# A change to a kernel

A Trainium2 kernel in Tile. Each change is traced through the code before it is run; then its result is given, and at the end why.

## The inputs

From the reference program:

~~~python
kernel_name = 'mk_xattn_seq_d2_seqx_r4_f3f353'
~~~

The reference program's inputs, by name, type and shape:

~~~text
x: float32 [8, 100, 512]
ctx_2048: float32 [8, 361, 512]
L0_xattn_w_q: float32 [512, 512]
L0_xattn_w_k: float32 [512, 512]
L0_xattn_w_v: float32 [512, 512]
L0_xattn_w_o: float32 [512, 512]
L0_xattn_alpha: float32 []
L1_xattn_ln1_scale: float32 [512]
L1_xattn_ln1_offset: float32 [512]
L1_xattn_wq1: float32 [512, 2048]
L1_xattn_bq1: float32 [2048]
L1_xattn_wk1: float32 [512, 2048]
L1_xattn_bk1: float32 [2048]
L1_xattn_wv1: float32 [512, 2048]
L1_xattn_bv1: float32 [2048]
L1_xattn_wo1: float32 [2048, 512]
L1_xattn_bo1: float32 [512]
L1_xattn_bias_k1: float32 [1, 1, 16, 128]
L1_xattn_bias_v1: float32 [1, 1, 16, 128]
L1_xattn_ln2_scale: float32 [512]
L1_xattn_ln2_offset: float32 [512]
L1_xattn_wq2: float32 [512, 2048]
L1_xattn_bq2: float32 [2048]
L1_xattn_wk2: float32 [512, 2048]
L1_xattn_bk2: float32 [2048]
L1_xattn_wv2: float32 [512, 2048]
L1_xattn_bv2: float32 [2048]
L1_xattn_wo2: float32 [2048, 512]
L1_xattn_bo2: float32 [512]
L1_xattn_bias_k2: float32 [1, 1, 16, 128]
L1_xattn_bias_v2: float32 [1, 1, 16, 128]
L1_xattn_ln_mlp_scale: float32 [512]
L1_xattn_ln_mlp_offset: float32 [512]
L1_xattn_w_fc1: float32 [512, 2048]
L1_xattn_b_fc1: float32 [2048]
L1_xattn_w_fc2: float32 [2048, 512]
L1_xattn_b_fc2: float32 [512]
~~~

## The kernel

This version passes the check below. Parts that the changes do not touch are left out, as marked.

~~~python
import math
from contextlib import ExitStack
import concourse.bass as bass
import concourse.tile as tile
from concourse import mybir
from concourse.masks import make_identity
from concourse._compat import with_exitstack
F32 = mybir.dt.float32
AF = mybir.ActivationFunctionType
ALU = mybir.AluOpType
AX = mybir.AxisListType
PSUM = bass.MemoryType.PSUM
DRAM = bass.MemoryType.DRAM
B, L, S, D = 8, 100, 361, 512
H, K, F = 16, 128, 2048
P = 128
DT = D // P
S1 = S + 1
TS = S - 2 * P
QB = 2
NQ = QB * L
R = H * L
NG = 3
HEADS = ((0, 6), (6, 12), (12, 16))
ROWS = ((0, 576), (576, 1088), (1088, 1600))
PAIRS = ((64, 320), (576, 832), (1088, 1344))
WHOLE = ((0, 5), (5, 10), (10, 16))
LONE = 64
GWIDTH = 576
KH = 181
B11, B21, B22, T1, T2, T3, T4 = range(7)
A11, A12, A22, A13, A23, A33, M1, M2, M3, M4 = range(10)
LN_EPS = 1e-5
W_SLOTS, V_SLOTS, C_SLOTS, P_SLOTS = 6, 2, 2, 3
TURN_BEHIND = 30
QD = 32
class Ring:
    def __init__(self, pool, shape, tag, slots, fill):
        self.pool, self.shape, self.tag, self.slots, self.fill = pool, shape, tag, slots, fill
        self.order, self.left, self.tiles, self.next = [], {}, {}, 0
    def plan(self, key):
        if key not in self.left:
            self.order.append(key)
            self.left[key] = 0
        self.left[key] += 1
    def issue(self):
        while self.next < len(self.order):
            if self.next >= self.slots and self.left[self.order[self.next - self.slots]]:
                return
            key = self.order[self.next]
            name = "_".join(map(str, key))
            self.tiles[key] = self.pool.tile(self.shape, F32, tag=self.tag, name=name)
            self.fill(key, self.tiles[key])
            self.next += 1
    def used(self, key):
        self.left[key] -= 1
        if not self.left[key]:
            del self.tiles[key]
@with_exitstack
def two_cross_attentions(ctx: ExitStack, tc: tile.TileContext, a: dict, out: bass.AP):
    nc = tc.nc
    const = ctx.enter_context(tc.tile_pool(name="const", bufs=1))
    wpool = ctx.enter_context(tc.tile_pool(name="w", bufs=W_SLOTS))
    vpool = ctx.enter_context(tc.tile_pool(name="v", bufs=V_SLOTS))
    cpool = ctx.enter_context(tc.tile_pool(name="c", bufs=C_SLOTS))
    work = ctx.enter_context(tc.tile_pool(name="work", bufs=2))
    small = ctx.enter_context(tc.tile_pool(name="small", bufs=6))
    dram = ctx.enter_context(tc.tile_pool(name="scratch", bufs=1, space=DRAM))
    ps_s = ps_t = ps_mm = ctx.enter_context(tc.tile_pool(name="ps", bufs=8, space=PSUM))
    def psum(pool, shape, name):
        return pool.tile(shape, F32, tag=pool.name, name=name)
    cTd = [dram.tile([P, 7 * 2 * KH], F32, tag=f"cTd{b}", name=f"cTd{b}") for b in range(B)]
    cxd = [dram.tile([P, 10 * P], F32, tag=f"cxd{b}", name=f"cxd{b}") for b in range(B)]
    xd = [dram.tile([L, D], F32, tag=f"xd{b}", name=f"xd{b}") for b in range(B)]
    wod = {}
    for l in range(2):
        for cp in range(2):
            wod[l, cp] = dram.tile([P, 4, 8, P], F32, tag=f"wod{l}_{cp}", name=f"wod{l}_{cp}")
    wkd = {}
    for l in range(2):
        for p in range(H // 2):
            wkd[l, p] = dram.tile([P, 2 * D], F32, tag=f"wkd{l}_{p}", name=f"wkd{l}_{p}")
    sbd, pbd = {}, {}
    for l in range(2):
        for b in range(B):
            sbd[l, b] = dram.tile([1, R], F32, tag=f"sbd{l}_{b}", name=f"sbd{l}_{b}")
            pbd[l, b] = dram.tile([1, R], F32, tag=f"pbd{l}_{b}", name=f"pbd{l}_{b}")
    def rows_of(ap):
        return ap.rearrange("(c p) n -> p c n", p=P)
    def fill_w(key, t):
        if key[0] != "wqe" or key[1]:
            load_w(nc.sync, key, t)
    def load_w(queue, key, t):
# ... lines 94 to 111 left out
        elif kind == "wo":
            l, _, cp, block = key[1:]
            if block[0] == "S":
                nc.sync.dma_start(out=t.rearrange("p (h n) -> p h n", h=8), in_=wod[l, cp][:, S_PLACE[block]])
                return
            c, half = cp + 2 * (block == "A22"), int(block[2]) - 1
            src = a[f"L1_xattn_wo{l + 1}"][half * 1024 : (half + 1) * 1024, c * P : (c + 1) * P]
            src = src.rearrange("(h p) n -> p h n", p=P)
        elif kind == "f1":
            src = rows_of(a["L1_xattn_w_fc1"][:, key[2] * 256 : (key[2] + 1) * 256])
        elif kind == "f2":
            c, half = key[2:]
            src = a["L1_xattn_w_fc2"][half * 1024 : (half + 1) * 1024, c * P : (c + 1) * P]
            src = src.rearrange("(h p) n -> p h n", p=P)
        else:
            return
        return queue.dma_start(out=t.rearrange("p (c n) -> p c n", c=src.shape[1]), in_=src)
    def fill_ctx0(key, t):
        src = a["ctx_2048"][key[2]]
        t = t[:, : 3 * D].rearrange("p (k n) -> p k n", k=3)
        nc.sync.dma_start(out=t[:, :2, :], in_=src[: 2 * P].rearrange("(c p) n -> p c n", p=P))
        nc.sync.dma_start(out=t[:TS, 2, :], in_=src[2 * P :])
    def fill_ctx(key, t):
        if key[1] < 0:
            return fill_ctx0(key, t)
        src = a["ctx_2048"][key[2]]
        t = t.rearrange("p (m u n) -> p m u n", m=2, n=P)
        nc.sync.dma_start(out=t[:, :, A11, :], in_=src[:P].rearrange("p (m n) -> p m n", m=2)[:, :, :P])
        nc.sync.dma_start(
            out=t[:, :, A12:A13, :], in_=src[P : 2 * P].rearrange("p (m u n) -> p m u n", m=2, n=P)
        )
        nc.sync.dma_start(
            out=t[:TS, :, A13:A33, :], in_=src[2 * P :].rearrange("p (m u n) -> p m u n", m=2, n=P)
        )
        d = cxd[key[2]].rearrange("p (m u n) -> p m u n", m=2, n=P)
        nc.sync.dma_start(out=t[:, :, M1:, :], in_=d[:, :, 1:, :])
        nc.sync.dma_start(out=t[:TS, :, A33, :], in_=d[:TS, :, 0, :])
    def fill_cT(key, t):
        if key[1] >= 0:
            nc.sync.dma_start(out=t.rearrange("p u c s -> p (u c s)"), in_=cTd[key[2]])
    rings = {
        "ctx": Ring(cpool, [P, 20 * P], "ctx", C_SLOTS, fill_ctx),
        "ctx0": Ring(work, [P, 9 * GWIDTH // 2], "pT", 2, fill_ctx0),
        "cT": Ring(cpool, [P, 7, 2, KH], "cT", C_SLOTS, fill_cT),
        "w": Ring(wpool, [P, 1024], "w", W_SLOTS, fill_w),
        "v": Ring(vpool, [P, 1024], "v", V_SLOTS, fill_w),
    }
    def w4(key):
        return rings["w"].tiles[key].rearrange("p (c n) -> p c n", c=DT)
    def w8(key):
        return rings["w"].tiles[key].rearrange("p (h n) -> p h n", h=8)
    def w2(key):
        return rings["w"].tiles[key].rearrange("p (h n) -> p h n", h=2)
    units = []
    def unit(fn, *keys):
        return fn, keys
    def emit():
        for _, keys in units:
            for ring, key in keys:
                rings[ring].plan(key)
        for ring in rings.values():
            ring.issue()
        for fn, keys in units:
            fn()
            for ring, key in keys:
                rings[ring].used(key)
                rings[ring].issue()
    Z = const.tile([P, DT, QB, R], F32, tag="Z", name="Z")
    zf = Z.rearrange("p c b r -> p (c b r)")
    def carve(i):
        return zf[:, i * 2048 : (i + 1) * 2048].rearrange("p (c n) -> p c n", c=DT)
    wq0, wk0, wqk, wv0, wo0, woT = (carve(i) for i in range(6))
    qT0 = zf[:, :3200].rearrange("p (c n) -> p c n", c=DT)
    wvo = carve(2)
    O = const.tile([P, 2, 2, 8, NQ], F32, tag="O", name="O")
    of = O.rearrange("p i j h t -> p (i j h t)")
    x0 = []
    for tag, n in (("y", 3), ("pb", 2), ("h", 1), ("h", 1), ("hT", 1)):
        bufs = {} if tag == "h" else {"bufs": 1}
        t = work.tile([P, n * D], F32, tag=tag, name=f"x_{len(x0)}", **bufs)
        x0 += [t[:L, i * D : (i + 1) * D] for i in range(n)]
    for c in range(DT):
        rows = slice(c * P, (c + 1) * P)
        nc.sync.dma_start(out=wq0[:, c, :], in_=a["L0_xattn_w_q"][rows])
        nc.scalar.dma_start(out=wk0[:, c, :], in_=a["L0_xattn_w_k"][rows])
    for b in range(B):
        (nc.sync, nc.scalar)[b % 2].dma_start(out=x0[b], in_=a["x"][b])
    ident = const.tile([P, P], F32, tag="ident", name="ident")
    make_identity(nc, ident)
    alpha = const.tile([P, 1], F32, tag="alpha", name="alpha")
    nc.gpsimd.dma_start(out=alpha, in_=a["L0_xattn_alpha"].partition_broadcast(P))
    VA = ("bq1", "bk1", "bias_k1", "bv1", "bias_v1", "b_fc1")
    VC = ("bq2", "bk2", "bias_k2", "bv2", "bias_v2")
    VB = ("ln1_scale", "ln1_offset", "ln2_scale", "ln2_offset", "ln_mlp_scale", "ln_mlp_offset")
    VB += ("bo1", "bo2", "b_fc2")
    def rows_tile(names, n, i):
        t = zf[: len(names) * n, 12288 + i * P : 12288 + (i + 1) * P]
        for i, v in enumerate(names):
            v = a["L1_xattn_" + v]
            v = v.rearrange("o t h k -> (o t h) k") if len(v.shape) == 4 else v.rearrange("(h k) -> h k", k=P)
            nc.gpsimd.dma_start(out=t[i * n : (i + 1) * n, :], in_=v)
        return t
    rows_a = rows_tile(VA, H, 0)
    rows_c = rows_tile(VC, H, 1)
    rows_b = rows_tile(VB, DT, 2)
    vecs = const.tile([P, len(VA) + len(VC), H], F32, tag="vecs", name="vecs")
    vec_b = const.tile([P, len(VB), DT], F32, tag="vec_b", name="vec_b")
    vec = {v: vecs[:, i, :] for i, v in enumerate(VA + VC)}
    dv = const.tile([P, 2, H], F32, tag="dv", name="dv")
    dq = const.tile([P, 2, H], F32, tag="dq", name="dq")
    ones = const.tile([P, 1], F32, tag="ones", name="ones")
    nc.gpsimd.memset(ones, 1.0)
    bqs = const.tile([P, 2, H], F32, tag="bqs", name="bqs")
    E = const.tile([P, 2, DT, H], F32, tag="E", name="E")
    e0 = const.tile([H, 2], F32, tag="e0", name="e0")
    half = const.tile([L, 1], F32, tag="half", name="half")
    nc.gpsimd.memset(half, -0.5)
    mv = const.tile([L, B, 2], F32, tag="mv", name="mv")
    rstd = const.tile([L, B], F32, tag="rstd", name="rstd")
    pp = [const.tile([P, 2, 3 * P], F32, tag=f"p{i}", name=f"p{i}") for i in range(P_SLOTS)]
    for t in pp:
        nc.gpsimd.memset(t[:, :, S:], 0.0)
    def vectors():
        for names, t, n, dst in (
            (VA, rows_a, H, vecs[:, : len(VA), :]),
            (VC, rows_c, H, vecs[:, len(VA) :, :]),
            (VB, rows_b, DT, vec_b),
        ):
            m = len(names) * n
            pv = psum(ps_mm, [P, m], "pv")
            nc.tensor.transpose(pv, t, ident[:m, :m])
            nc.vector.tensor_copy(dst.rearrange("p n h -> p (n h)"), pv)
        for l in range(2):
            n = l + 1
            nc.vector.tensor_scalar(bqs[:, l, :], vec[f"bq{n}"], 1.0 / math.sqrt(K), None, ALU.mult)
            nc.vector.tensor_tensor(dv[:, l, :], vec[f"bias_v{n}"], vec[f"bv{n}"], ALU.subtract)
            nc.vector.tensor_tensor(dq[:, l, :], vec[f"bias_k{n}"], vec[f"bk{n}"], ALU.subtract)
            nc.vector.tensor_tensor(dq[:, l, :], dq[:, l, :], vec[f"bq{n}"], ALU.mult)
            pe = psum(ps_mm, [H, 1], f"pe{l}")
            nc.tensor.matmul(pe, dq[:, l, :], ones, start=True, stop=True)
            nc.vector.tensor_scalar(e0[:, l : l + 1], pe, 1.0 / math.sqrt(K), None, ALU.mult)
    count = [0]
    evacs = [0]
    def evacuate(dst, src):
        evacs[0] += 1
        if evacs[0] % 2:
            nc.vector.tensor_copy(dst, src)
        else:
            nc.scalar.copy(dst, src)
    def bias_score(p, rows, nsb):
        nc.gpsimd.tensor_copy(p[:rows, S:S1], nsb)
    def exps(name, p, sc, rows, n, nsb):
        nm = small.tile([P, 1], F32, tag="nm", name=f"nm_{name}")
        den = small.tile([P, 1], F32, tag="den", name=f"den_{name}")
        nc.vector.tensor_scalar(
            p[:rows, :S], sc[:rows, :S], -1.0, nsb, ALU.mult, ALU.min, accum_out=nm[:rows]
        )
        nc.scalar.activation(
            p[:rows, :n], p[:rows, :n], AF.Exp, bias=nm[:rows], scale=-1.0, accum_out=den[:rows]
        )
        return den
    def normalise(name, p, den, rows, n):
        rden = small.tile([P, 1], F32, tag="rden", name=f"rden_{name}")
        nc.vector.reciprocal(rden[:rows], den[:rows])
        nc.scalar.mul(p[:rows, :n], p[:rows, :n], rden[:rows])
    def transposed(name, p, rows, dst):
        pt = psum(ps_t, [P, 3, P], f"ppt_{name}")
        for k in range(3):
            nc.tensor.transpose(pt[:, k, :rows], p[:rows, k * P : (k + 1) * P], ident[:rows, :rows])
        evacuate(dst, pt[:, :, :rows])
    def turned(p, dst, tiles, rows, quarter):
        keys = slice(quarter * QD, (quarter + 1) * QD)
        src = p[:, :tiles, :].rearrange("p m (k j b) -> p m k j b", k=3, b=QD)
        dst = dst.rearrange("p k (m i a) -> p m k i a", m=tiles, a=QD)
        with tc.high_priority(offset=-TURN_BEHIND):
            for i in range(rows // QD):
                nc.vector.transpose(dst[keys, :, :, i, :], src[i * QD : (i + 1) * QD, :, :, quarter, :])
    xs, loads = {}, [0]
    def load_rows(b, src=None, tag="h"):
        xs[b] = work.tile([L, D], F32, tag=tag, name=f"xr_{b}_{loads[0]}")
        loads[0] += 1
        nc.sync.dma_start(out=xs[b], in_=xd[b] if src is None else src)
    def keep_rows(b):
        st = small.tile([L, 6], F32, tag="stats", name=f"stats_{b}")
        nc.vector.bn_stats(st, xs[b])
        nc.sync.dma_start(out=xd[b], in_=xs.pop(b))
        nc.vector.bn_aggr(mv[:, b, :], st)
        var = small.tile([L, 1], F32, tag="var", name=f"var_{b}")
        nc.vector.tensor_scalar(var, mv[:, b, 1:2], LN_EPS, None, ALU.add)
        nc.gpsimd.tensor_tensor(rstd[:, b : b + 1], var, half, ALU.pow)
    xT = of[:, : DT * B * L].rearrange("p (c n) -> p c n", c=DT)
    q0s = xT[:, :2, :]
    def first():
        nc.scalar.dma_start(out=wv0, in_=rows_of(a["L0_xattn_w_v"]))
        nc.scalar.dma_start(out=wo0, in_=rows_of(a["L0_xattn_w_o"]))
        pqk = [psum(ps_mm if m < 3 else ps_s, [P, D], f"pqk_{m}") for m in range(DT)]
        for c in range(DT):
            for m in range(DT):
                nc.tensor.matmul(
                    pqk[m], wq0[:, c, m * P : (m + 1) * P], wk0[:, c, :], start=(c == 0), stop=(c == DT - 1)
                )
        for m in range(DT):
            nc.scalar.mul(wqk[:, m, :], pqk[m], 1.0 / math.sqrt(D))
        for c in range(DT):
            for hf in range(2):
                pt = psum(ps_t, [P, 4 * L], f"px_{c}_{hf}")
                for n in range(4):
                    nc.tensor.transpose(
                        pt[:, n * L : (n + 1) * L], x0[4 * hf + n][:, c * P : (c + 1) * P], ident[:L, :L]
                    )
                nc.vector.tensor_copy(xT[:, c, hf * 4 * L : (hf + 1) * 4 * L], pt)
# ... lines 323 to 345 left out
    def ctx0(b):
        t = rings["ctx0" if b % 2 else "ctx"].tiles["ctx", -1, b]
        return t[:, : 3 * D].rearrange("p (k n) -> p k n", k=3)
    def ctx_sums(b):
        cx = ctx0(b).rearrange("p k (m u n) -> p k m u n", m=2, n=P)
        t = work.tile([P, 2, 5, P], F32, tag="pb", name=f"msum_{b}", bufs=1)
        nc.gpsimd.tensor_tensor(t[:, :, 1], cx[:, 0, :, 1], cx[:, 1, :, 1], ALU.add)
        nc.gpsimd.tensor_tensor(t[:, :, 2], t[:, :, 1], cx[:, 0, :, 0], ALU.subtract)
        nc.gpsimd.tensor_tensor(t[:, :, 3], cx[:, 0, :, 1], cx[:, 0, :, 0], ALU.subtract)
        nc.gpsimd.tensor_tensor(t[:, :, 4], cx[:, 1, :, 0], t[:, :, 2], ALU.subtract)
        nc.gpsimd.tensor_tensor(t[:TS, :, 0], cx[:TS, 2, :, 0], cx[:TS, 2, :, 1], ALU.subtract)
        out = cxd[b].rearrange("p (m u n) -> p m u n", m=2, n=P)
        tc.keep_in_program_order(nc.sync.dma_start(out=out[:, :, 1:, :], in_=t[:, :, 1:, :]))
        nc.sync.dma_start(out=out[:TS, :, 0, :], in_=t[:TS, :, 0, :])
    def ctx_transposed(b):
        ct, cx = rings["cT"].tiles["cT", -1, b], ctx0(b)
# ... lines 362 to 376 left out
        nc.vector.tensor_tensor(ct[:, T4], ct[:, B21], ct[:, T2], ALU.subtract)
        nc.sync.dma_start(out=cTd[b], in_=ct.rearrange("p u c s -> p (u c s)"))
    def plain_scores(sc, ct, q1, q2, q12):
        rows = q1.shape[2]
        for off, blocks in ((0, ((q1, B11), (q2, B21))), (KH, ((q1, T3), (q12, B22)))):
            n = 0
            for q, blk in blocks:
                for c in range(2):
                    nc.tensor.matmul(
                        sc[:rows, off : off + KH], q[:, c, :], ct[:, blk, c, :], start=(n == 0), stop=(n == 3)
                    )
                    n += 1
    den0 = {}
    def l0_scores(b):
        ct = rings["cT"].tiles["cT", -1, b]
        sc = psum(ps_s, [P, 2 * KH], f"sc0_{b}")
        cols = slice(b * L, (b + 1) * L)
        plain_scores(sc, ct, qT0[:, :2, cols], qT0[:, 2:, cols], q0s[:, :, cols])
        p = pp[b // 2 % P_SLOTS][:, b % 2, :]
        den0[b] = p, exps(f"0_{b}", p, sc, L, S, None)
    pT0, xc0 = {}, {}
    def l0_normed(b):
        p, den = den0[b]
        normalise(f"0_{b}", p, den, L, S)
    def l0_probs(b):
        p, _ = den0.pop(b)
        load_rows(b, a["x"][b])
        pT0[b] = work.tile([P, 3, P], F32, tag="sums", name=f"pT0_{b}")
        transposed(f"0_{b}", p, L, pT0[b][:, :, :L])
    def l0_mixed(b):
        cx, pT = ctx0(b), pT0.pop(b)
        xc0[b] = work.tile([P, DT, L], F32, tag=("y", "hT")[b % 2], name=f"xc_{b}", bufs=1)
        ps = psum(ps_mm, [P, DT, L], f"pxc_{b}")
        for c in range(DT):
            for t in range(3):
                w = TS if t == 2 else P
                nc.tensor.matmul(
                    ps[:, c, :], cx[:w, t, c * P : (c + 1) * P], pT[:w, t, :L], start=(t == 0), stop=(t == 2)
                )
        nc.scalar.copy(xc0[b], ps)
    def l0_out(b):
        xc = xc0.pop(b)
        ps = psum(ps_mm, [L, D], f"pd0_{b}")
        for c in range(DT):
            nc.tensor.matmul(ps, xc[:, c, :], wvo[:, c, :], start=(c == 0), stop=(c == DT - 1))
        nc.vector.scalar_tensor_tensor(xs[b], ps, alpha[:L], xs[b], ALU.mult, ALU.add)
        keep_rows(b)
    def key0(kind, b):
        return "ctx0" if kind == "ctx" and b % 2 else kind, (kind, -1, b)
    def layer0_units():
        res = [unit(first)]
        def turned(b):
            return [unit(lambda: ctx_transposed(b), key0("ctx", b), key0("cT", b))] if b < B else []
        def scored(b):
            return [unit(lambda: l0_scores(b), key0("cT", b))] if b < B else []
        def normed0(b):
            return [unit(lambda: l0_normed(b))] if b < B else []
        def weights(p):
            return [unit(lambda: bias_weights(p), ("w", ("wqe", 0, p)))] if p < H // 2 else []
        def summed(p):
            key = "w", ("wqe", 0, p)
            return [unit(lambda: bias_sums(0, p, dk0[0][:, p * 2 * K : (p + 1) * 2 * K], True), key)]
        res += turned(0) + scored(0) + [unit(out_weight)] + normed0(0) + [unit(vectors)] + turned(1)
        res += weights(0) + weights(1) + weights(2) + weights(3)
        for b in range(B):
            res.append(unit(lambda b=b: l0_probs(b)))
            res += scored(b + 1)
            res.append(unit(lambda b=b: l0_mixed(b), key0("ctx", b)))
            res.append(unit(lambda b=b: ctx_sums(b), key0("ctx", b)))
            res += turned(b + 2) + normed0(b + 1)
            res += weights(b + 4)
            if b == 0:
                res.append(unit(bias_vectors))
            res.append(unit(lambda b=b: l0_out(b)))
            for p in ((), (0, 1), (2, 3), (4,), (5,), (6,), (7,), ())[b]:
                res += summed(p)
        return res
    hTs = {}
    def normed(n, q, c):
        if c == 0:
            if n < 2:
                hTs[n, q] = work.tile([P, DT, NQ], F32, tag="hT", name=f"hT_{n}_{q}", bufs=1)
            elif q % 2 == 0:
                t = cpool.tile([P, 7 * 2 * KH], F32, tag="cT", name=f"hT_{n}_{q}")
# ... lines 461 to 463 left out
                hTs["mlp", q // 2] = t
            for j in range(QB):
                b = q * QB + j
                h = hTs["rows", j] = xs.pop(b)
                nc.vector.tensor_scalar(h, h, mv[:, b, 0:1], rstd[:, b : b + 1], ALU.subtract, ALU.mult)
        pt = psum(ps_t, [P, NQ], f"ph_{n}_{q}_{c}")
        for j in range(QB):
            nc.tensor.transpose(
                pt[:, j * L : (j + 1) * L], hTs["rows", j][:, c * P : (c + 1) * P], ident[:L, :L]
# ... lines 473 to 476 left out
    def broadcast(queue, out, l, name, cols):
        v = a[f"L1_xattn_{name}{l + 1}"]
        v = v.rearrange("o t h k -> (o t h k)") if len(v.shape) == 4 else v
        return queue.dma_start(out=out, in_=v[cols].partition_broadcast(P))
    def bias_sums(l, p, dk, pinned):
        w = w4(("wqe", l, p))
        for c in range(DT):
            for h in range(2):
                wh = w[:, c, h * K : (h + 1) * K]
                ins = nc.vector.scalar_tensor_tensor(
                    wh, wh, 1.0 / math.sqrt(K), dk[:, h * K : (h + 1) * K], ALU.mult, ALU.mult,
                    accum_out=E[:, l, c, 2 * p + h : 2 * p + h + 1],
                )
                if pinned:
                    tc.keep_in_program_order(ins)
    def bias_keys(l, p):
        cols = slice(p * 2 * K, (p + 1) * 2 * K)
        dk = work.tile([P, 2, 2 * K], F32, tag="h", name=f"dk_{l}_{p}")
        broadcast(nc.sync, dk[:, 0, :], l, "bias_k", cols)
        broadcast(nc.sync, dk[:, 1, :], l, "bk", cols)
        nc.gpsimd.tensor_tensor(dk[:, 0, :], dk[:, 0, :], dk[:, 1, :], ALU.subtract)
        bias_sums(l, p, dk[:, 0, :], False)
    dk0 = [zf[:, i * 2048 : (i + 1) * 2048] for i in (3, 4)]
    def bias_vectors():
        for t, name in zip(dk0, ("bias_k", "bk")):
            tc.keep_in_program_order(broadcast(nc.gpsimd, t, 0, name, slice(0, H * K)))
        tc.keep_in_program_order(nc.vector.tensor_tensor(dk0[0], dk0[0], dk0[1], ALU.subtract))
    def bias_weights(p):
        tc.keep_in_program_order(load_w(nc.gpsimd, ("wqe", 0, p), rings["w"].tiles["wqe", 0, p]))
    nsbs = {}
    def bias_scores(l, q):
        hT = hTs[l, q]
# ... lines 509 to 511 left out
        sT = work.tile([H, NQ], F32, tag="sT", name=f"sT_{l}_{q}", bufs=1)
        nc.vector.tensor_scalar(sT, ps, e0[:, l : l + 1], -1.0, ALU.add, ALU.mult)
        nsb = work.tile([P, QB, 13], F32, tag="nsb", name=f"nsb_{l}_{q}")
# ... lines 515 to 524 left out
    def wk_transposed(l, p):
        raw, wkT = w4(("wkr", l, p)), w2(("wkT", l, 0, p))
        for j in range(2):
            pt = psum(ps_t, [P, D], f"pwk_{l}_{p}_{j}")
            for c in range(DT):
                nc.tensor.transpose(pt[:, c * P : (c + 1) * P], raw[:, c, j * K : (j + 1) * K], ident)
            evacuate(wkT[:, j, :], pt)
        nc.sync.dma_start(out=wkd[l, p], in_=rings["w"].tiles["wkT", l, 0, p])
    qs = {}
    def queries(l, q, h):
# ... lines 535 to 544 left out
        qs[h] = work.tile([P, NQ], F32, tag="q", name=f"q_{l}_{q}_{h}", bufs=3)
# ... lines 546 to 559 left out
    pTs, probs, sums = {}, {}, {}
    def lone_tile(l, q, j):
        p = pp[count[0] % P_SLOTS]
        count[0] += 1
        nsb = nsbs[l, q][:LONE, j, 0:1]
        bias_score(p[:, 0, :], LONE, nsb)
        both = work.tile([P, 2, LONE], F32, tag="sums", name=f"both_{l}_{q}_{j}")
        nc.gpsimd.tensor_tensor(both, Z[:, :2, j, :LONE], Z[:, 2:, j, :LONE], ALU.add)
        sc = psum(ps_s, [P, 2 * KH], f"sc_{l}_{q}_{j}")
        plain_scores(sc, rings["cT"].tiles["cT", l, q * QB + j], Z[:, :2, j, :LONE], Z[:, 2:, j, :LONE], both)
        den = exps(f"{l}_{q}_{j}", p[:, 0, :], sc, LONE, S1, nsb)
        probs[l, q, j, 0] = p, [den], LONE
    def pair_sums(l, q, j, r):
        a1, a2 = Z[:, :, j, r : r + P], Z[:, :, j, r + P : r + 2 * P]
        t = work.tile([P, 3, 2, P], F32, tag="sums", name=f"sums_{l}_{q}_{j}_{r}")
        nc.gpsimd.tensor_tensor(t[:, 0], a2[:, :2, :], a2[:, 2:, :], ALU.add)
        nc.gpsimd.tensor_tensor(t[:, 1], t[:, 0], a1[:, :2, :], ALU.subtract)
        nc.gpsimd.tensor_tensor(t[:, 2], a1[:, 2:, :], t[:, 1], ALU.subtract)
        nc.gpsimd.tensor_tensor(a2[:, :2, :], a2[:, :2, :], a1[:, :2, :], ALU.subtract)
        sums[l, q, j, r] = {
            "A11": a1[:, :2, :], "A12": a1[:, 2:, :], "A22": a2[:, 2:, :],
            "S1": t[:, 0], "S2": t[:, 1], "S3": a2[:, :2, :], "S4": t[:, 2],
        }
    state = {}
    def product(ps, a, blk, first):
        st = state["now"]
        for c in range(2):
            nc.tensor.matmul(
                ps[:, :KH],
                st["a"][a][:, c, :],
                st["ct"][:, blk, c, :],
                start=(first and c == 0),
                stop=(c == 1),
                skip_group_check=not first,
            )
# ... lines 595 to 632 left out
    def pair_exps(key, m):
        l, q, j, r = key
        p = state[key]["p"][m]
        nm = small.tile([P, 1], F32, tag="nm", name=f"nm_{l}_{q}_{j}_{r}_{m}")
        den = small.tile([P, 1], F32, tag="den", name=f"den_{l}_{q}_{j}_{r}_{m}")
        nc.vector.tensor_reduce(nm, p[:, :S1], AX.X, ALU.max, negate=True)
        nc.scalar.activation(p[:, :S1], p[:, :S1], AF.Exp, bias=nm, accum_out=den)
        probs[key][1].append(den)
    def rows_normed(l, q, j, r, m):
        p, dens, rows = probs[l, q, j, r]
        normalise(f"{l}_{q}_{j}_{r}_{m}", p[:, m, :], dens[m], rows, S1)
    def columns(l, q, g, j):
        r0, r1 = ROWS[g]
        if (l, q, g, j) not in pTs:
            t = work.tile([P, 9 * GWIDTH // 2], F32, tag="pT", name=f"pT_{l}_{q}_{g}_{j}")
            pTs[l, q, g, j] = t[:, : 9 * (r1 - r0) // 2].rearrange("p (u n) -> p u n", u=9)
        return pTs[l, q, g, j][:, :6, :].rearrange("p (k h) n -> p k (h n)", k=3)
    def column_sums(l, q, g, j, engine=nc.gpsimd):
        t, t3 = pTs[l, q, g, j], columns(l, q, g, j)
        nc.sync.dma_start(out=pbd[l, q * QB + j][:, slice(*ROWS[g])], in_=t3[TS : TS + 1, 2, :])
        engine.tensor_tensor(t[:, 6], t[:, 1], t[:, 0], ALU.subtract)
        engine.tensor_tensor(t[:, 1], t[:, 1], t[:, 3], ALU.subtract)
        engine.tensor_tensor(t[:, 7], t[:, 3], t[:, 6], ALU.subtract)
        engine.tensor_tensor(t[:, 8], t[:, 2], t[:, 7], ALU.subtract)
    def rows_turned(l, q, g, j, r, quarter):
        p, dens, rows = probs[l, q, j, r]
        n = rows * len(dens)
        c0 = r - ROWS[g][0]
        turned(p, columns(l, q, g, j)[:, :, c0 : c0 + n], len(dens), rows, quarter)
        if r + n == ROWS[g][1] and quarter == 3:
            column_sums(l, q, g, j)
    def last_turned(l, q, g, j, r, m):
        p, _, rows = probs[l, q, j, r]
        c0 = r - ROWS[g][0] + m * P
        transposed(f"{l}_{q}_{r}_{m}", p[:, m, :], rows, columns(l, q, g, j)[:, :, c0 : c0 + rows])
        if m:
            column_sums(l, q, g, j, nc.vector)
    mixes = {}
    def mixed(l, q, g, j, m, part):
        cx = rings["ctx"].tiles["ctx", l, q * QB + j].rearrange("p (m u n) -> p m u n", m=2, n=P)[:, m]
        pT = pTs[l, q, g, j]
        r0, r1 = ROWS[g]
        h = (r1 - r0) // 2
        c11, c12 = Z[:, 2 * m, j, r0 : r0 + h], Z[:, 2 * m, j, r0 + h : r1]
        c21, c22 = Z[:, 2 * m + 1, j, r0 : r0 + h], Z[:, 2 * m + 1, j, r0 + h : r1]
        def add(ps, blk, u, first=False, more=True, last=True, w=P):
            nc.tensor.matmul(
                ps, cx[:w, blk, :], pT[:w, u, :], start=first, stop=last, skip_group_check=more
            )
        name = f"{l}_{q}_{g}_{j}_{m}"
        if part == 0:
            x, z = psum(ps_mm, [P, h], f"mx_{name}"), psum(ps_mm, [P, h], f"mz_{name}")
            mixes[m] = x, z
            add(x, A11, 0, True, False)
            nc.scalar.copy(c11, x)
            add(z, M1, 6, True, False, False)
            add(z, A23, 5, more=False, w=TS)
            nc.scalar.copy(c22, z)
            return
        x, z = mixes[m]
        if part == 1:
            add(x, M2, 7)
            nc.scalar.copy(c12, x)
            add(z, M4, 3, last=False)
            add(z, A33, 5, w=TS)
            nc.vector.tensor_tensor(c12, z, c12, ALU.add)
        elif part == 2:
            add(x, M3, 1)
            y = psum(ps_mm, [P, h], f"my_{name}")
            add(y, A12, 2, True, False, False)
            add(y, A13, 4, more=False, w=TS)
            nc.vector.tensor_tensor(c22, x, c22, ALU.add)
            nc.vector.tensor_tensor(c11, y, c11, ALU.add)
        else:
            add(x, A22, 8, last=False)
            add(x, A23, 4, w=TS)
            nc.scalar.copy(c21, x)
    pbs = {}
    def bias_probs(l, q, g):
        h0, h1 = WHOLE[g]
        t = work.tile([P, QB, 600], F32, tag="pb", name=f"pb_{l}_{q}_{g}", bufs=1)
        for j in range(QB):
            src = pbd[l, q * QB + j].rearrange("o r -> (o r)")[h0 * L : h1 * L]
            nc.sync.dma_start(out=t[:, j, : (h1 - h0) * L], in_=src.partition_broadcast(P))
        pbs[l, q] = t, h0
    def head_out(l, q, h):
        w = rings["v"].tiles["wv", l, q, h // 2].rearrange("p (c n) -> p c n", c=DT)
        t, h0 = pbs[l, q]
        add = t[:, :, (h - h0) * L : (h - h0 + 1) * L]
        nc.gpsimd.tensor_scalar(add, add, dv[:, l, h : h + 1], 1.0, ALU.mult, ALU.mult)
        ps = psum(ps_mm, [P, NQ], f"po_{l}_{q}_{h}")
        for c in range(DT):
            nc.tensor.matmul(
                ps,
                w[:, c, (h % 2) * K : (h % 2 + 1) * K],
                Z[:, c, :, h * L : (h + 1) * L],
                start=(c == 0),
                stop=(c == DT - 1),
            )
        nc.vector.scalar_tensor_tensor(
            O[:, h // 8, q % 2, h % 8, :].rearrange("p (b t) -> p b t", b=QB),
            ps.rearrange("p (b t) -> p b t", b=QB),
            vec[f"bv{l + 1}"][:, h : h + 1],
            add,
            ALU.add,
            ALU.add,
        )
    OB = {(i, j): O[:, i, j] for i in range(2) for j in range(2)}
    ys, mm = {}, {}
    def weight_sums(l, cp, ch):
        w = rings["w"].tiles["wor", l, cp, ch].rearrange("p (u n) -> p u n", u=4)
        a11, a12, a21, a22 = (w[:, u] for u in range(4))
        nc.gpsimd.tensor_tensor(a22, a21, a22, ALU.add)
        nc.gpsimd.tensor_tensor(a21, a21, a11, ALU.subtract)
        nc.gpsimd.tensor_tensor(a11, a22, a11, ALU.subtract)
        nc.gpsimd.tensor_tensor(a12, a12, a11, ALU.subtract)
        nc.sync.dma_start(
            out=wod[l, cp][:, :, 2 * ch : 2 * ch + 2, :], in_=w.rearrange("p u (h n) -> p u h n", h=2)
        )
    def out_sums(stage):
        if stage == 0:
            nc.vector.tensor_tensor(OB[0, 0], OB[0, 1], OB[0, 0], ALU.subtract)
            nc.vector.tensor_tensor(OB[1, 0], OB[1, 0], OB[1, 1], ALU.subtract)
            nc.gpsimd.tensor_tensor(OB[0, 1], OB[0, 1], OB[1, 1], ALU.subtract)
            nc.gpsimd.tensor_tensor(OB[1, 0], OB[1, 0], OB[0, 0], ALU.add)
        else:
            nc.vector.tensor_tensor(OB[1, 1], OB[1, 1], OB[0, 0], ALU.subtract)
    S_PLACE = {"S1": 3, "S2": 0, "S3": 2, "S4": 1}
    PRODUCTS = {
        "P1": ("A11", 0, 0), "P2": ("A12", 1, 0), "P3": ("S4", 1, 1), "P5": ("S1", 0, 0),
        "P6": ("S2", 1, 1), "P7": ("S3", 0, 1), "P4": ("A22", 1, 0),
    }
    def attn_out(l, hf, cp, name):
        if (l, hf) not in ys:
            ys[l, hf] = work.tile([P, DT, 2 * NQ], F32, tag="y", name=f"y_{l}_{hf}", bufs=1)
# ... lines 768 to 771 left out
        more = name in ("P7", "P4")
        if not more:
            mm["wo", cp] = psum(ps_mm, [P, NQ], f"pwo_{l}_{hf}_{cp}_{name}")
        ps = mm["wo", cp]
        for h in range(8):
            nc.tensor.matmul(
                ps, w[:, h, :], OB[i, j][:, h, :], start=(h == 0 and not more), stop=(h == 7), skip_group_check=more
            )
        def plus(dst, bias, src):
            nc.vector.scalar_tensor_tensor(dst, ps, bias, src, ALU.add, ALU.add)
        if name == "P1":
            nc.scalar.copy(c21, ps)
# ... lines 784 to 797 left out
    def back(y, off, b, then, chunks=range(DT)):
        if b not in pbacks:
            pbacks[b] = psum(ps_t, [L, D], f"pb_{b}")
        ps = pbacks[b]
        for c in chunks:
            nc.tensor.transpose(ps[:, c * P : (c + 1) * P], y[:, c, off : off + L], ident)
        if DT - 1 not in chunks:
            return
        del pbacks[b]
        nc.vector.tensor_tensor(xs[b], ps, xs[b], ALU.add)
        then(b)
    gs, ts, ws = {}, {}, {}
    def right_sums(engine, b11, b12, b21, b22, t1, t2, t4):
        engine.tensor_tensor(t1, b12, b11, ALU.subtract)
        engine.tensor_tensor(t2, b22, t1, ALU.subtract)
        engine.tensor_tensor(b12, b12, b22, ALU.subtract)
        engine.tensor_tensor(t4, b21, t2, ALU.subtract)
    def left_sums(engine, a11, a12, a21, a22, s1, s2, s4):
        engine.tensor_tensor(s1, a21, a22, ALU.add)
        engine.tensor_tensor(s2, s1, a11, ALU.subtract)
        engine.tensor_tensor(s4, a12, s2, ALU.subtract)
        engine.tensor_tensor(a21, a21, a11, ALU.subtract)
    def blocks_of(t, n):
        return [t[:, i * n : (i + 1) * n, j * NQ : (j + 1) * NQ] for i in range(2) for j in range(2)]
    def hidden_in(hf):
        h = blocks_of(hTs["mlp", hf], 2)
        t = work.tile([P, 3, 2, NQ], F32, tag="pb", name=f"ht_{hf}", bufs=1)
        right_sums(nc.vector, *h, t[:, 0], t[:, 1], t[:, 2])
        ts["h", hf] = dict(zip(("B11", "T3", "B21", "B22", "T1", "T2", "T4"), h + [t[:, i] for i in range(3)]))
        g0, g1 = (of[:, i * 3200 : (i + 1) * 3200].rearrange("p (f t) -> p f t", f=8) for i in range(2))
        t = zf[:, 6400:11200].rearrange("p (u f t) -> p u f t", u=3, f=8)
        g = [x[:, :, j * NQ : (j + 1) * NQ] for x in (g0, g1) for j in range(2)]
        gs[hf] = g
        ts["g", hf] = dict(zip(("B11", "T3", "B21", "B22", "T1", "T2", "T4"), g + [t[:, i] for i in range(3)]))
    def hidden_sums(hf, k):
        w1, w2 = w4(("f1", hf, k)), w4(("f1", hf, 4 + k))
        t = work.tile([P, 3, 2, 256], F32, tag="pT", name=f"fs_{hf}_{k}")
        blocks = [w1[:, :2], w1[:, 2:], w2[:, :2], w2[:, 2:]]
        left_sums(nc.gpsimd, *blocks, t[:, 0], t[:, 1], t[:, 2])
        ws["h", hf, k] = dict(zip(("A11", "A12", "S3", "A22", "S1", "S2", "S4"), blocks + [t[:, i] for i in range(3)]))
    def hidden(hf, k, part):
        a, b = ws["h", hf, k], ts["h", hf]
        c11, c12, c21, c22 = (g[:, 2 * k : 2 * k + 2, :] for g in gs[hf])
        key = "h", hf, k
        def add(name, sa, sb, first=False):
            if first:
                mm[key, name] = psum(ps_mm, [P, 2, NQ], f"p{name}_{hf}_{k}")
            ps = mm[key, name]
            for f in range(2):
                for c in range(2):
                    nc.tensor.matmul(
                        ps[:, f, :], a[sa][:, c, f * P : (f + 1) * P], b[sb][:, c, :],
                        start=first and f == c == 0, stop=f == c == 1, skip_group_check=True,
                    )
            return ps
        def gelu(dst, src, block):
            for f in range(2):
                i = block * 8 + 2 * k + f
                nc.scalar.activation(dst[:, f, :], src[:, f, :], AF.Gelu, bias=vec["b_fc1"][:, i : i + 1])
# ... lines 857 to 872 left out
    def mlp_sums(hf, c):
        blocks = [w8(("f2", hf, cc, half)) for cc in (c, c + 2) for half in range(2)]
        t = cpool.tile([P, 20 * P], F32, tag="ctx", name=f"fs1_{hf}_{c}")
        t = t[:, :2048].rearrange("p (u f n) -> p u f n", u=2, f=8)
        s4 = work.tile([P, 8, P], F32, tag="pT", name=f"fs4_{hf}_{c}")
        left_sums(nc.vector, *blocks, t[:, 0], t[:, 1], s4)
        ws["o", hf, c] = dict(zip(("A11", "A12", "S3", "A22", "S1", "S2", "S4"), blocks + [t[:, 0], t[:, 1], s4]))
    def mlp_out(hf, c, part, between=lambda: None):
        if (c, part) == (0, 0):
            n = DT * 2 * NQ
# ... lines 883 to 885 left out
        key = "o", hf, c
        def add(name, sa, sb, first=False):
            if first:
                mm[key, name] = psum(ps_mm, [P, NQ], f"p{name}_{hf}_{c}")
            ps = mm[key, name]
            for f in range(8):
                nc.tensor.matmul(
                    ps, a[sa][:, f, :], b[sb][:, f, :],
                    start=first and f == 0, stop=f == 7, skip_group_check=True,
                )
                if f == 3:
                    between()
            return ps
        def biased(dst, ps, cc):
            nc.scalar.activation(dst, ps, AF.Identity, bias=vec_b[:, 8, cc : cc + 1])
# ... lines 901 to 909 left out
        else:
            biased(c21, add("fx", "A22", "T4"), c + 2)
    def store(b):
        nc.sync.dma_start(out=out[b], in_=xs.pop(b))
    W = "w"
    steps = [(l, q, g) for l in range(2) for q in range(B // QB) for g in range(NG)]
    def e_units(l):
        return [unit(lambda p=p: bias_keys(l, p), (W, ("wqe", l, p))) for p in range(H // 2)]
    def project_units(n):
        l, q, g = steps[n]
        res = []
        if g == 0:
            res += [unit(lambda c=c: normed(l, q, c)) for c in range(DT)]
            res.append(unit(lambda: bias_scores(l, q)))
        later = None
        h0, h1 = HEADS[g]
        ready = next(h for h in range(H) if (h + 1) * L >= PAIRS[g][0] + 2 * P)
        for h in range(h0, h1):
            if q == 0 and h % 2 == 0:
                if later:
                    res += later
                    later = None
                key = "wkT", l, 0, h // 2
                res.append(unit(lambda p=h // 2: wk_transposed(l, p), (W, ("wkr", l, h // 2)), (W, key)))
            res.append(unit(lambda h=h: queries(l, q, h), (W, ("wq", l, q, h // 2))))
            if later:
                res += later
            later = [unit(lambda h=h: wide_queries(l, q, h), (W, ("wkT", l, q, h // 2)))]
            if h == ready:
                later.append(unit(lambda: pair_sums(l, q, 0, PAIRS[g][0])))
        return res + later
    def mix_units(n, j):
        l, q, g = steps[n]
        return [
            unit(lambda m=m, part=part: mixed(l, q, g, j, m, part), ("ctx", ("ctx", l, q * QB + j)))
            for m in range(2)
            for part in range(4)
        ]
    def out_units(n):
        l, q, g = steps[n]
        res = [unit(lambda h=h: head_out(l, q, h), ("v", ("wv", l, q, h // 2))) for h in range(*WHOLE[g])]
        return [unit(lambda: bias_probs(l, q, g))] + res
    def rows_unit(q, tag="h"):
        return unit(lambda: [load_rows(q * QB + j, tag=tag) for j in range(QB)])
    def sums_units(l):
        return [
            unit(lambda cp=cp, ch=ch: weight_sums(l, cp, ch), (W, ("wor", l, cp, ch)))
            for cp in range(2)
            for ch in range(4)
        ]
    def product_units(l, hf, *names):
        return [
            unit(lambda cp=cp, name=name: attn_out(l, hf, cp, name), (W, ("wo", l, hf, cp, PRODUCTS[name][0])))
            for name in names
            for cp in range(2)
        ]
    def close_units(l, hf):
        res = [unit(lambda: out_sums(0))]
        res += product_units(l, hf, "P3") + [unit(lambda: out_sums(1))] + product_units(l, hf, "P5", "P6", "P7")
        fetch = [unit(lambda b=b: load_rows(b)) for b in range(hf * 4, hf * 4 + 4)]
        last = [
            unit(lambda j=j: back(ys[l, hf], j * L, hf * 4 + j, keep_rows)) for j in range(4)
        ]
        return res + fetch[:2] + product_units(l, hf, "P4") + last[:1] + fetch[2:3] + last[1:2] + fetch[3:] + last[2:]
    def mlp_units(hf):
        norm = []
        for q in (2 * hf, 2 * hf + 1):
            norm.append(rows_unit(q, "sums"))
            norm += [unit(lambda q=q, c=c: normed(2, q, c)) for c in range(DT)]
        hid, mlp = [unit(lambda: hidden_in(hf))], []
        for k in range(4):
            keys = [(W, ("f1", hf, k)), (W, ("f1", hf, 4 + k))]
            sums = unit(lambda k=k: hidden_sums(hf, k), *keys)
            hid.insert(len(hid) - 2 if k else 0, sums)
            hid += [unit(lambda k=k, part=part: hidden(hf, k, part), *keys) for part in range(4)]
        for c in range(2):
            a11, a12, a21, a22 = ((W, ("f2", hf, cc, half)) for cc in (c, c + 2) for half in range(2))
            mlp.insert(len(mlp) - 1 if c else 0, unit(lambda c=c: mlp_sums(hf, c), a11, a12, a21, a22))
            for part, keys in enumerate(((a11, a12), (), (a21,), (a22,))):
                mlp.append(unit(lambda c=c, part=part: mlp_out(hf, c, part), *keys))
        def ends(j, chunks=range(DT)):
            return unit(lambda: back(ys["mlp", hf], j * L, hf * 4 + j, store, chunks))
        def fetch(*js):
            return unit(lambda: [load_rows(hf * 4 + j) for j in js])
        end = [fetch(2, 3), ends(2), ends(3), fetch(0, 1)]
        end += [ends(j, cs) for cs in (range(3), range(3, 4)) for j in range(2)]
        return norm, hid, mlp, end
    def woven(x, y):
        if not x:
            return y
        res, k = [], 0
        for n, u in enumerate(x):
            res.append(u)
            upto = (n + 1) * len(y) // len(x)
            res += y[k:upto]
            k = upto
        return res
    def score_units(n, j):
        l, q, g = steps[n]
        key = "cT", ("cT", l, q * QB + j)
        pairs = [PAIRS[g][0], PAIRS[g][0] + 2 * P]
        res = []
        def end(r):
            res = [unit(lambda m=m: rows_normed(l, q, j, r, m)) for m in range(2 if r else 1)]
            if n == len(steps) - 1 and j and r == pairs[1]:
                return res + [unit(lambda m=m: last_turned(l, q, g, j, r, m)) for m in range(2)]
            return res + [unit(lambda x=x: rows_turned(l, q, g, j, r, x)) for x in range(4)]
        late = []
        if g == 0:
            res.append([unit(lambda: lone_tile(l, q, j), key)])
            late = end(0)
        for m, r in enumerate(pairs):
            after = [r + 2 * P] if m == 0 else [pairs[0]] if j == 0 else []
            for part in range(4):
                u = [unit(lambda r=r, part=part: pair_part(l, q, j, r, part), key)]
                if part < 3:
                    n = (len(late) + 2 - part) // (3 - part)
                    u, late = late[:n] + u, late[n:]
                if part == 1:
                    jj = j if m == 0 else j + 1
                    u += [unit(lambda x=x, jj=jj: pair_sums(l, q, jj, x)) for x in after]
                res.append(u)
            late = end(r)
            res[-1], late = late[:1] + res[-1], late[1:]
        res.append(late)
        return res
    units += layer0_units()
    units.append(rows_unit(0))
    units += project_units(0)
    for n, (l, q, g) in enumerate(steps):
        ahead = project_units(n + 1) if n + 1 < len(steps) else []
        half_ahead = (len(ahead) + 1) // 2
        for j in range(QB):
            fill = []
            k = 2 * g + j
            if q % 2 == 0 and (l or q):
                closing = close_units(*((l, q // 2 - 1) if q else (l - 1, 1)))
                fill += {2: closing[:9], 3: closing[9:]}.get(k, [])
            elif q % 2:
                fill += {0: product_units(l, q // 2, "P1"), 2: product_units(l, q // 2, "P2")}.get(k, [])
            mix = mix_units(n, 0) if j else mix_units(n - 1, 1) if n else []
            part = ahead[:half_ahead] if j == 0 else ahead[half_ahead:]
            outs = []
            if n == len(steps) - 1:
                outs = held[:6] if j == 0 else held[6:9]
            elif j and n:
                outs = out_units(n - 1)
                if n == len(steps) - 2:
                    held, outs = outs + out_units(n), []
            part = woven(part, outs) if len(part) > len(outs) else woven(outs, part)
            if mix:
                lead = (len(part) + 2) // 3 if ahead else len(part) - 2 + j
                fill += part[:lead]
                part = part[lead:]
                fill += woven(part, mix) if len(part) > len(mix) else woven(mix, part)
            else:
                fill += part
            if l == 0 and q == 2:
                fill += e_units(1)[4 * k // 3 : 4 * (k + 1) // 3]
            if l == 0 and q % 2:
                fill += sums_units(q // 2)[4 * k // 3 : 4 * (k + 1) // 3]
            if g == 1 and j and n < len(steps) - 2:
                fill.append(rows_unit((q + 1) % 4))
            groups = score_units(n, j)
            k = 0
            for i, us in enumerate(groups):
                units += us
                upto = (i + 1) * len(fill) // len(groups)
                units += fill[k:upto]
                k = upto
    n = len(steps) - 1
    drain = mix_units(n, 1) + out_units(n) + close_units(1, 1)
    norm, hid, mlp, end = mlp_units(0)
    norm1, hid1, mlp1, end1 = mlp_units(1)
    units += held[9:] + norm[:5] + woven(drain, norm[5:])
    def whole():
        for fn, _ in end1[1:4]:
            fn()
    mlp1[-1] = unit(lambda: mlp_out(1, 1, 3, whole), *mlp1[-1][1])
    units += hid + woven(mlp, norm1) + woven(hid1, end) + mlp1[:-1] + end1[:1] + mlp1[-1:] + end1[4:]
    emit()
_OUT = ((B, L, D), "float32")
def kernel(**inputs):
    import numpy as _np
    import concourse.bacc as _bacc
    from concourse.bass_utils import run_bass_kernel_spmd as _run
    nc = _bacc.Bacc("TRN2", target_bir_lowering=False, num_devices=1)
    arrays, args = {}, {}
    for name, value in inputs.items():
        v = _np.ascontiguousarray(value)
        arrays[f"in_{name}_dram"] = v
        args[name] = nc.dram_tensor(
# ... lines 1102 to 1104 left out
    out = nc.dram_tensor("out_0_dram", shape, mybir.dt.from_np(_np.dtype(dtype)), kind="ExternalOutput").ap()
    with tile.TileContext(nc) as tc:
        two_cross_attentions(tc, args, out)
    r = _run(nc, [arrays], core_ids=[0])
    return r.results[0]["out_0_dram"]
~~~

## The check

Each version is built for the chip and then run in the instruction-level simulator with its race detector on. The run must end, and the outputs must be finite and agree with the reference within bounds. A version can fail by a data race, a semaphore race, a deadlock, NaN or inf, wrong values, a read of memory that it has not written, or a refusal by the build. The simulator fills memory that was never written with NaN and refuses most reads of bytes that still belong to an earlier tile. Tile gives a tile its slot at its first write; tiles of one tag take their slots in the order in which the code first writes them, while other ready work may be reordered; a deadlock over slots is found when the kernel is built.

## Change 1, to the kernel above

~~~diff
--- before.py
+++ after.py
@@ -186,10 +186,11 @@
     O = const.tile([P, 2, 2, 8, NQ], F32, tag="O", name="O")
     of = O.rearrange("p i j h t -> p (i j h t)")
     x0 = []
-    for tag, n in (("y", 3), ("pb", 2), ("h", 1), ("h", 1), ("hT", 1)):
-        bufs = {} if tag == "h" else {"bufs": 1}
-        t = work.tile([P, n * D], F32, tag=tag, name=f"x_{len(x0)}", **bufs)
-        x0 += [t[:L, i * D : (i + 1) * D] for i in range(n)]
+    for b in range(B):
+        if b < QB:
+            x0.append(work.tile([L, D], F32, tag="h", name=f"x_{b}"))
+        else:
+            x0.append(of[:L, 3200 + (b - QB) * D : 3200 + (b - QB + 1) * D])
     for c in range(DT):
         rows = slice(c * P, (c + 1) * P)
         nc.sync.dma_start(out=wq0[:, c, :], in_=a["L0_xattn_w_q"][rows])
@@ -286,15 +287,16 @@
         with tc.high_priority(offset=-TURN_BEHIND):
             for i in range(rows // QD):
                 nc.vector.transpose(dst[keys, :, :, i, :], src[i * QD : (i + 1) * QD, :, :, quarter, :])
-    xs, loads = {}, [0]
-    def load_rows(b, src=None, tag="h"):
+    xs, loads = dict(enumerate(x0)), [0]
+    def load_rows(b, tag="h"):
         xs[b] = work.tile([L, D], F32, tag=tag, name=f"xr_{b}_{loads[0]}")
         loads[0] += 1
-        nc.sync.dma_start(out=xs[b], in_=xd[b] if src is None else src)
-    def keep_rows(b):
+        nc.sync.dma_start(out=xs[b], in_=xd[b])
+    def keep_rows(b, store=True):
         st = small.tile([L, 6], F32, tag="stats", name=f"stats_{b}")
         nc.vector.bn_stats(st, xs[b])
-        nc.sync.dma_start(out=xd[b], in_=xs.pop(b))
+        if store:
+            nc.sync.dma_start(out=xd[b], in_=xs.pop(b))
         nc.vector.bn_aggr(mv[:, b, :], st)
         var = small.tile([L, 1], F32, tag="var", name=f"var_{b}")
         nc.vector.tensor_scalar(var, mv[:, b, 1:2], LN_EPS, None, ALU.add)
@@ -400,7 +402,6 @@
         normalise(f"0_{b}", p, den, L, S)
     def l0_probs(b):
         p, _ = den0.pop(b)
-        load_rows(b, a["x"][b])
         pT0[b] = work.tile([P, 3, P], F32, tag="sums", name=f"pT0_{b}")
         transposed(f"0_{b}", p, L, pT0[b][:, :, :L])
     def l0_mixed(b):
@@ -420,7 +421,7 @@
         for c in range(DT):
             nc.tensor.matmul(ps, xc[:, c, :], wvo[:, c, :], start=(c == 0), stop=(c == DT - 1))
         nc.vector.scalar_tensor_tensor(xs[b], ps, alpha[:L], xs[b], ALU.mult, ALU.add)
-        keep_rows(b)
+        keep_rows(b, b >= QB)
     def key0(kind, b):
         return "ctx0" if kind == "ctx" and b % 2 else kind, (kind, -1, b)
     def layer0_units():
@@ -742,10 +743,11 @@
     def weight_sums(l, cp, ch):
         w = rings["w"].tiles["wor", l, cp, ch].rearrange("p (u n) -> p u n", u=4)
         a11, a12, a21, a22 = (w[:, u] for u in range(4))
-        nc.gpsimd.tensor_tensor(a22, a21, a22, ALU.add)
-        nc.gpsimd.tensor_tensor(a21, a21, a11, ALU.subtract)
-        nc.gpsimd.tensor_tensor(a11, a22, a11, ALU.subtract)
-        nc.gpsimd.tensor_tensor(a12, a12, a11, ALU.subtract)
+        with tc.high_priority(offset=-TURN_BEHIND):
+            nc.gpsimd.tensor_tensor(a22, a21, a22, ALU.add)
+            nc.gpsimd.tensor_tensor(a21, a21, a11, ALU.subtract)
+            nc.gpsimd.tensor_tensor(a11, a22, a11, ALU.subtract)
+            nc.gpsimd.tensor_tensor(a12, a12, a11, ALU.subtract)
         nc.sync.dma_start(
             out=wod[l, cp][:, :, 2 * ch : 2 * ch + 2, :], in_=w.rearrange("p u (h n) -> p u h n", h=2)
         )
@@ -990,7 +992,7 @@
         def ends(j, chunks=range(DT)):
             return unit(lambda: back(ys["mlp", hf], j * L, hf * 4 + j, store, chunks))
         def fetch(*js):
-            return unit(lambda: [load_rows(hf * 4 + j) for j in js])
+            return unit(lambda: [load_rows(hf * 4 + j, "h" if j < 2 else "sums") for j in js])
         end = [fetch(2, 3), ends(2), ends(3), fetch(0, 1)]
         end += [ends(j, cs) for cs in (range(3), range(3, 4)) for j in range(2)]
         return norm, hid, mlp, end
@@ -1034,7 +1036,6 @@
         res.append(late)
         return res
     units += layer0_units()
-    units.append(rows_unit(0))
     units += project_units(0)
     for n, (l, q, g) in enumerate(steps):
         ahead = project_units(n + 1) if n + 1 < len(steps) else []
@@ -1067,7 +1068,7 @@
             if l == 0 and q == 2:
                 fill += e_units(1)[4 * k // 3 : 4 * (k + 1) // 3]
             if l == 0 and q % 2:
-                fill += sums_units(q // 2)[4 * k // 3 : 4 * (k + 1) // 3]
+                fill = woven(fill, sums_units(q // 2)[4 * k // 3 : 4 * (k + 1) // 3])
             if g == 1 and j and n < len(steps) - 2:
                 fill.append(rows_unit((q + 1) % 4))
             groups = score_units(n, j)
~~~

### Trace

1. Diff, in order.
 - `x0`: batches 0 and 1 become `work` tiles of tag `h`. Batches 2 to 7 become views of `of`, columns 3200 + (b-2)*512. Tags `y`, `pb`, `hT` lose their early tiles.
 - `xs` starts as `dict(enumerate(x0))`, and `load_rows` loses `src`.
 - `keep_rows` gains `store`; the DMA to `xd[b]` and the `xs.pop(b)` sit under it.
 - `l0_probs` no longer loads `a["x"][b]`.
 - `l0_out` calls `keep_rows(b, b >= QB)`.
 - `weight_sums`: four GpSimd operations get a lower priority.
 - `mlp_units.fetch`: batches j = 2, 3 use tag `sums`.
 - `rows_unit(0)` before `project_units(0)` is removed.
 - `sums_units` are woven into `fill` instead of appended.

2. The views. `O` is [P, 2, 2, 8, 200], 6400 columns. `xT` takes `of[:, :4*8*100]`, columns 0 to 3199. Batch 2 starts at 3200, batch 4 at 4224, and batch 7 covers 5760 to 6271. All lie inside 6400 and none touches `xT` or `q0s`. The views have 100 partitions from partition 0, so the transposes with `ident[:L, :L]` keep their shapes. Lines 323 to 345, which hold parts of `first` and `out_weight`, are left out, so another use of `of` beyond 3200 cannot be excluded there.

3. Do the views survive until their last read? `first` only reads `x0` in the printed lines. `l0_out(b)` updates `xs[b]` in place with `scalar_tensor_tensor`, VectorE with one PSUM tensor `ps` and one SBUF tensor, which is legal. Then bn_stats reads it, and for b >= 2 the store reads it. The next printed writer of `O` is `head_out`, entered through `out_units(n - 1)` from step 1, after the layer 0 units. Its write follows those accesses in the trace, and Tile adds waits for overlaps within one tile. This place holds.

4. Could the two `h` tiles jam the tag? `h` has 2 slots, taken by `x_0` and `x_1`. In layer 0 no other `h` tile is made now: `load_rows` is gone from `l0_probs`, and `bias_keys` runs only through `e_units(1)`. The next `h` tiles are the rows of batches 2 and 3, from `rows_unit(1)` at q = 0, g = 1, j = 1. By then `normed(0, 0, c)` for c = 0 to 3 has been coded, with its transposes as last readers. The slots free themselves, so there is no cycle.

5. Does `normed(0, 0, 0)` find its rows without `rows_unit(0)`? For b = 0 and 1 the call `keep_rows(b, False)` skips the pop, so `xs[0]` and `xs[1]` still name the updated tiles. `h = hTs["rows", j] = xs.pop(b)` gets them, and `mv` and `rstd` are produced by the remaining lines of `keep_rows`. The values are the same as a round trip through DRAM would give. For b = 2 the pop occurs and `rows_unit(1)` later reloads `xd[2]`, stored by `keep_rows(2, True)`. This first consumer is sound.

6. The skipped store has other consumers to account for. Every `load_rows` reads `xd[b]`. The callers are `rows_unit`, the `fetch` of `close_units`, and the `fetch` of `mlp_units`. The first trips for batch 0:
 - Layer 0: `keep_rows(0, False)`, so no write of `xd[0]`.
 - Step l = 0, q = 0: `normed` pops `xs[0]` and overwrites the tile in place by `tensor_scalar(h, h, mv..., rstd..., ALU.subtract, ALU.mult)`. The residual value in SBUF is now lost, and its slot goes to a later `h` tile.
 - Step l = 0, q = 2: `closing = close_units(0, 0)`, since q // 2 - 1 = 0. Its `fetch = [unit(lambda b=b: load_rows(b)) for b in range(hf * 4, hf * 4 + 4)]` runs b = 0, 1, 2, 3.
 - `load_rows(0)` then issues `nc.sync.dma_start(out=xs[b], in_=xd[b])` with b = 0.
 - `back(ys[0, 0], 0, 0, keep_rows)` adds it: `tensor_tensor(xs[b], ps, xs[b], ALU.add)`, and only then does `keep_rows(0)` with its default `store=True` write `xd[0]`.

7. Who writes `xd[0]` before that load? The printed text has a single write to `xd`, inside `keep_rows`. Its callers are `l0_out`, with store False for b = 0 and 1, and `back` in `close_units`, which comes after the load. In the old text `l0_out(0)` stored unconditionally, and that store served both the removed `rows_unit(0)` and this residual fetch. The diff removes the store but keeps the second reader. The left-out lines are not changed by the diff. `normed` is partly left out, and no printed line suggests that it stores raw rows; its rows are already normalised in place by then, so even a store there would not hold the residual. Batch 1 follows the same path. Batch 2 has its store, as do 3 to 7.

8. Is the read satisfied by other bytes? `xd0` is a tile of its own in the DRAM pool, and no other printed line fills it. The memory is either NaN from the simulator's fill, or a tile read with no prior write. Both are reads of memory never written, and no schedule can help, since the only writer depends on that read.

9. Remaining places.
 - `weight_sums`: the operations stay in tracked order, and the DMA to `wod` depends on them. The sums of half 0 are coded at q = 1, while the `S` blocks are read from `close_units` at q = 2. `emit` plans ring keys from the final unit list, so the weave moves plan and use together. `woven([], y)` returns y, so nothing is dropped.
 - `fetch` with `sums`: [100, 512] needs 512 columns, while the largest printed `sums` tile has 3*2*128 = 768. For half 0, `woven(mlp, norm1)` has finished its `sums` rows before `end` starts, and both slots are released by their transposes. Batches 0 and 1 take `h`. No cycle appears.
 - Space: the removed tiles reused tags that have larger or equal later users, so SBUF does not grow.

10. Weighing. The views, the handover to `normed` and the tags hold. The certain fault is the residual fetch of `xd[0]` and `xd[1]` in `close_units(0, 0)`, with no store before it on any schedule. A NaN would spread from it through `back`, but the unwritten read comes first. The forecast is a failure by a read of memory that was never written.

Verdict before the run: it reads memory that it has not written, or goes out of bounds (chance of passing: 3 in 100).

### Result

The version produced NaN or inf.

~~~text
NonfiniteError: xd0_94 has 51200 nan elements, 100%
~~~

## Trying a fix

Steps 6 to 8 found it: `xd0_94` is scratch tile `xd0`, and 51200 NaN, 100%, is all of its 100 × 512 elements. The repair must restore the store for batches 0 and 1 while `store=False` still keeps `xs[b]` for `normed`.

~~~diff
--- before.py
+++ after.py
@@ -296,6 +296,5 @@
         st = small.tile([L, 6], F32, tag="stats", name=f"stats_{b}")
         nc.vector.bn_stats(st, xs[b])
-        if store:
-            nc.sync.dma_start(out=xd[b], in_=xs.pop(b))
+        nc.sync.dma_start(out=xd[b], in_=xs.pop(b) if store else xs[b])
         nc.vector.bn_aggr(mv[:, b, :], st)
         var = small.tile([L, 1], F32, tag="var", name=f"var_{b}")
~~~

`xd[0]` and `xd[1]` are now written in layer 0 before `close_units(0, 0)` loads them, and the tiles still pass directly to `normed`. Its in-place overwrite must follow the DMA's read, which Tile orders. No tile or ring key is added, so counts and space stay. The remaining risk is a later fault, in the views of `of` or the `sums` rows, hidden by the NaN. Chance of passing: 90 in 100.

The patched version passed the check.

The run confirms the cure: the stores that feed the residual loads are back, and `normed` still takes batches 0 and 1 from SBUF without a reload. The patch gives up one part of the change, the skipped layer 0 stores of those two batches. The other hunks passed only together, so none is proven alone, and the patched version was not run on a chip.

## Why change 1 failed

The rule comes from the code: a scratch tensor must be stored before `load_rows` reads it. In the first kernel, `nc.sync.dma_start(out=xd[b], in_=xs.pop(b))` ran for every batch, so the residual survived the in-place work in `normed`. A chip would be harmed too: the failing code leaves `xd[0]` and `xd[1]` with whatever bytes were there, and those are added as the residual (not run).

The trace in hindsight. The forecast named the right fault, but the result reports it as NaN or inf, while the verdict and step 10 expected the report of an unwritten read. Step 6 found the fault by following the skipped store to its second reader, and step 7 looked for another printed write and found none in time.

One detail in step 9 is false: "The sums of half 0 are coded at q = 1". The argument of `sums_units(q // 2)` is the layer, so q = 1 builds the sums of layer 0, used by both halves, and q = 3 those of layer 1. Each still precedes its first use: the `S` blocks of layer 0 are first read at l = 0, q = 2, and those of layer 1 in layer 1.

The patched version settles, for the simulator, the doubts about the left-out lines of `first` and `out_weight`, and the tags and the weave, since it keeps them all. For `normed` it is the failing run that answers: `xd0` was still all NaN, so its left-out lines had stored no rows there.

To carry over. When a change skips a store to scratch DRAM because the next reader now takes the SBUF tile, list every later load of that tensor and check that each still has a store before it, above all where the tile is then overwritten in place.
